# A change to a kernel

A Trainium2 kernel in raw Bass. Each change is traced through the code before it is run; then its result is given, and at the end why.

## The inputs

From the reference program:

~~~python
kernel_name = 'mk_lm_tower_d1_tok_ids512_r4_6e5a39'
~~~

The reference program's inputs, by name, type and shape:

~~~text
x: int32 [2, 1024]
mask_BS_i1_0: int32 [2, 1024]
itok_BS_0_999: int32 [2, 1024]
itok_BS_0_63: int32 [2, 1024]
mask_BS_i0_1: int32 [2, 1024]
mask_BS_b0_1: bool [2, 1024]
L0_tok_emb: float32 [128, 192]
L0_tok_Wq: float32 [2, 192, 192]
L0_tok_bq: float32 [2, 192]
L0_tok_Wk: float32 [2, 192, 192]
L0_tok_bk: float32 [2, 192]
L0_tok_Wv: float32 [2, 192, 192]
L0_tok_bv: float32 [2, 192]
L0_tok_Wo: float32 [2, 192, 192]
L0_tok_bo: float32 [2, 192]
L0_tok_W1: float32 [2, 768, 192]
L0_tok_b1: float32 [2, 768]
L0_tok_W2: float32 [2, 192, 768]
L0_tok_b2: float32 [2, 192]
L0_tok_g1: float32 [2, 192]
L0_tok_beta1: float32 [2, 192]
L0_tok_g2: float32 [2, 192]
L0_tok_beta2: float32 [2, 192]
L0_tok_gf: float32 [192]
L0_tok_betaf: float32 [192]
L0_tok_Wc: float32 [128, 192]
L0_tok_bc: float32 [128]
L0_attn_decay_logit: float32 [128]
L0_attn_W_out: float32 [128, 128]
L0_attn_b_out: float32 [128]
L0_attn_conv_w: float32 [128, 1, 5]
L0_attn_conv_b: float32 [128]
L0_attn_ln1_g: float32 [128]
L0_attn_ln1_b: float32 [128]
L0_attn_ln2_g: float32 [128]
L0_attn_ln2_b: float32 [128]
L0_attn_W1: float32 [256, 128]
L0_attn_b1: float32 [256]
L0_attn_W2: float32 [128, 256]
L0_attn_b2: float32 [128]
L0_ffn_Wg: float32 [128, 8]
L0_ffn_bg: float32 [8]
L0_ffn_W1: float32 [8, 128, 512]
L0_ffn_b1: float32 [8, 512]
L0_ffn_W2: float32 [8, 512, 128]
L0_ffn_b2: float32 [8, 128]
~~~

## The kernel

This version passes the check below. Parts that the changes do not touch are left out, as marked.

~~~python
from contextlib import ExitStack
import numpy as np
import concourse.bass as bass
from concourse import mybir
ALU = mybir.AluOpType
ACT = mybir.ActivationFunctionType
AX = mybir.AxisListType
F32 = mybir.dt.float32
BF16 = mybir.dt.bfloat16
F16 = mybir.dt.float16
I32 = mybir.dt.int32
U8 = mybir.dt.uint8
P = 128
B, T = 2, 1024
NB = T // P
CH = 512
NC = T // CH
BPC = CH // P
L, D, H, FF = 2, 192, 12, 768
DH = D // H
DLO, DHI = P, D - P
DM = 128
HID = 256
KC = 5
E, EH = 8, 512
EPS = 1e-5
# ... lines 27 to 40 left out
NT = (B * T + E * (P - 1)) // P
REGION = B * T + P
# ... lines 43 to 56 stand in the diff
ROW = U - LEAD
# ... lines 58 to 64 stand in the diff
        work_sems = []
        def sem(name, work=True):
            s = ctx.enter_context(nc.semaphore(name))
            if work:
                work_sems.append(s)
            return s
        ps = [ctx.enter_context(nc.psum_tensor(f"bank{i}", [P, CH], F32)) for i in range(8)]
# ... lines 72 to 92 left out
        idf = sb("idf", [P, P], F32)
# ... lines 94 to 96 left out
        colc = sb("colc", [P, 4], F32)
        bm = sb("bm", [P, D], F32)
        ones = sb("ones", [P, P], F32)
        onesb = sb("onesb", [P, P], BF16)
        epst = sb("epst", [P, 1], F32)
# ... lines 102 to 106 left out
        q0s = sb("q0s", [P, H, H], BF16)
# ... lines 108 to 128 left out
        cmv = sb("cmv", [P, 2, NB, 2], F32)
        cve = sb("cve", [P, 2, NB], F32)
        crs = sb("crs", [P, 2, NB], F32)
# ... lines 132 to 135 left out
        wos = sb("wos", [P, DM], F32)
        bo2s = sb("bo2s", [2, DM], F32)
        l12 = sb("l12", [P, 4], F32)
        aw1s = sb("aw1s", [P, HID], F32)
        ab1s = sb("ab1s", [P, 2], F32)
# ... lines 141 to 161 stand in the diff
                return layers.enter_context(nc.sbuf_tensor(name, shape, dt))
            stack = lsb("stack", [P, 2 * H, T], BF16)
# ... lines 164 to 167 left out
            hid = lsb("hid", [P, FF // P, CH], F32)
        h0 = sb("h0", [P, T], F32)
# ... lines 170 to 175 stand in the diff
            x1 = rsb("x1", T)
            st = rsb("st", T)
            d1 = rsb("d1", T)
# ... lines 179 to 198 stand in the diff
        pfull = hid[0:H, 0:4, :].rearrange("p (i a) b -> p i (a b)", i=2)
        padw = (ata[0:1, :], atb[0:1, :])
        arrive = sem("arrive", False)
        go = sem("go", False)
# ... lines 203 to 214 stand in the diff
        e_relu = sem("e_relu", False)
        ey_mm = sem("ey_mm", False)
        o_ready = sem("o_ready", False)
        dest_ready = sem("dest_ready", False)
        o_out = [sem(f"o_out{i}", False) for i in range(OBUF)]
# ... lines 220 to 227 left out
        dve_own = sem("dve_own")
# ... lines 229 to 280 left out
        z_ready = sem("z_ready")
        z_mm = sem("z_mm")
        ln_out = sem("ln_out")
# ... lines 284 to 289 left out
        c_rstd = sem("c_rstd")
# ... lines 291 to 293 left out
        lg_mm = sem("lg_mm")
        lg_sub = sem("lg_sub")
# ... lines 296 to 301 stand in the diff
        assert last - first + 1 == len(work_sems)
        ROUNDS = 1 + L + 1
        class Link:
            def __init__(self, eng, own):
                self.eng, self.own, self.count = eng, own, 0
            def link(self, ins):
                self.count += 1
                ins.then_inc(self.own, 1)
                self.eng.wait_ge(self.own, self.count)
# ... lines 311 to 316 left out
        class Stages:
            def __init__(self, eng):
                self.eng, self.count = eng, 0
            def meet(self):
                self.arrive()
                self.pass_()
# ... lines 323 to 325 left out
            def pass_(self):
                self.eng.wait_ge(stage, 4 * self.count)
# ... lines 328 to 338 left out
        def blk(n, k=1):
            return slice(n * P, (n + k) * P)
        def nat_bank(v):
            return ps[v % 4] if v < LEAD else ps[v % 2]
        def half(b):
            return slice(b * HH, (b + 1) * HH)
        consts = [
            (idf[:, :], ident), (bandf[:, :, :], band), (colc[:, :], cols), (embs[:, :], emb),
            (lfa[:, :], lnf[0:DLO, :]), (lfb[0:DHI, :], lnf[DLO:D, :]),
# ... lines 348 to 354 stand in the diff
        @block.sync
        def _(sp):
            def load_qkv(l):
                w = wqkv[bass.ds(l, 1), :, :].rearrange("o k n -> (o k) n")
# ... lines 359 to 377 left out
            with sp.Fori(0, B) as b:
                sp.dma_start(idsi, x[bass.ds(b, 1), :].to_broadcast([P, T])).then_inc(ids_in, 16)
                sp.dma_start(padu[:, :], pad[bass.ds(b, 1), :]).then_inc(pad_in, 16)
# ... lines 381 to 384 left out
                with sp.Fori(0, L) as l:
                    sp.dma_start(stack[R_BIAS:R_MAX, 0:H, :].rearrange("p h t -> p (h t)"), qrows).then_inc(rows_in, 16)
                    sp.dma_start(stack[R_MAX:K_ALL, H:2 * H, :].rearrange("p h t -> p (h t)"), krows).then_inc(rows_in, 16)
# ... lines 388 to 397 left out
                    load_qkv(1 - l)
# ... lines 399 to 435 stand in the diff
                                            pattern=[[1, D]], channel_multiplier=-DH))
            ch.link(nc.gpsimd.affine_select(out=bm[:, :], in_=bm[:, :], compare_op=ALU.is_ge, fill=0.0, base=DH - 1,
# ... lines 438 to 447 left out
            def rstd_of_half(j, w, c):
# ... lines 449 to 451 left out
                nc.gpsimd.tensor_tensor(crs[:, w, cb], cve[:, w, cb], colc[:, 3:4].to_broadcast([P, BPC]),
                                        ALU.pow).then_inc(c_rstd, 1)
            with pool.Fori(0, B) as b:
                end_round(pool, b * ROUNDS, True)
                with pool.Fori(0, L) as l:
# ... lines 457 to 459 left out
                    for s in range(U + 18):
                        u = s - 1
                        if 0 <= u < U and u % SHARE != SHARE - 1:
# ... lines 463 to 466 left out
                            nc.gpsimd.tensor_tensor(p2[:, u % RING, 0:w], p32[:, u % RING, 0:w], p1[:, u % RING, 0:w],
                                                    ALU.subtract).then_inc(p2_pool, 1)
                        n, r = divmod(s, H)
                        for g, at in ((0, 4), (1, 10)):
                            if r == at and n < NB:
# ... lines 472 to 478 left out
                                nc.gpsimd.tensor_tensor(
                                    pvt[:, g, 0, :, :], v0b[:, half(g), :],
                                    eg[:, n % 4, half(g)].unsqueeze(2).to_broadcast([P, HH, DH]),
                                    ALU.mult).then_inc(pvg_ready, 1)
# ... lines 483 to 492 left out
                for j in range(2 * NC):
                    rstd_of_half(j, *divmod(j, NC))
                sg.meet()
                for j in range(NB, 2 * NB):
                    rstd_of(j)
# ... lines 498 to 509 stand in the diff
            for i in range(NT):
                pool.wait_ge(dest_ready, i + 1)
                pool.wait_ge(o_ready, i + 1)
                nc.gpsimd.indirect_dma_start(
                    out=flat, out_offset=bass.IndirectOffsetOnAxis(ap=dest[:, i:i + 1], axis=0),
                    in_=ot[:, i % OBUF, :], in_offset=None, bounds_check=B * T - 1, oob_is_err=False).then_inc(o_out[i % OBUF], 16)
            for i in range(OBUF):
                pool.wait_ge(o_out[i], 16 * ((NT - 1 - i) // OBUF + 1))
        @block.scalar
        def _(act):
# ... lines 520 to 527 left out
            def norm_out(j, k, dst, gb):
                act.wait_ge(z_mm, j + 1)
# ... lines 530 to 532 left out
                ins.then_inc(ln_out, 1)
            def norm_out_d(n):
                act.wait_ge(z_mm, NB + n + 1)
                nc.scalar.activation(xn[:, 2 + n * P:2 + (n + 1) * P], ps[4 + n % 2][:, 0:P], ACT.Identity,
                                     bias=l12[:, 1:2], scale=l12[:, 0:1]).then_inc(ln_out, 1)
            with act.Fori(0, B) as b:
# ... lines 539 to 543 left out
                with act.Fori(0, L) as l:
                    sg.restart()
                    for n in range(NB):
                        act.wait_ge(qk_mm, n + 1)
                        nc.scalar.activation(nat[:, n, :, 0:DH],
                                             ps[n % 2][:, 0:2 * D].rearrange("p (h d) -> p h d", d=DH),
                                             ACT.Copy).then_inc(qk_p1, 1)
                        act.wait_ge(v_mm, n + 1)
                        nc.scalar.activation(vst[:, n, :, 0:DH],
                                             ps[2 + n % 2][:, 0:D].rearrange("p (h d) -> p h d", d=DH),
                                             ACT.Copy).then_inc(v_p1, 1)
# ... lines 555 to 557 left out
                        nc.scalar.activation(nat[:, n, H:2 * H, K_ROWS[1][0]:K_ROWS[1][0] + DH], r[:, H:2 * H, :],
                                             ACT.Copy).then_inc(qk_p2, 1)
                        act.wait_ge(v_res, n + 1)
                        nc.scalar.activation(vst[:, n, :, DH:2 * DH],
                                             resv[:, n % 2, :].rearrange("p (h d) -> p h d", d=DH),
                                             ACT.Copy).then_inc(v_p2, 1)
# ... lines 564 to 568 left out
                    for s in range(-LEAD, U + 18):
# ... lines 570 to 592 left out
                        if 0 <= s < U:
# ... lines 594 to 597 left out
                            nc.scalar.activation(p32[:, s % RING, 0:w], ps[2 + s % 3][:, 0:w], ACT.Exp).then_inc(p32_ready, 1)
                            nc.scalar.activation(p1[:, s % RING, 0:w], ps[2 + s % 3][:, 0:w], ACT.Exp).then_inc(p1_ready, 1)
                        for n in range(NB):
                            if s == H * (n + 1) + 9 + 1:
# ... lines 602 to 604 left out
                                nc.scalar.activation(atb[0:DHI, n * P + t0:(n + 1) * P],
                                                     ps[5][0:DHI, 2 * P + t0:3 * P], ACT.Copy).then_inc(at_copied, 1)
                    sg.meet()
                    act.wait_ge(wrest_in, 128)
                    for kind, i in SEQ_C:
# ... lines 610 to 614 left out
                        if kind == "hid":
                            act.wait_ge(h_mm, i + 1)
                            c, m = divmod(i, FF // P)
                            if c:
                                act.wait_ge(y_mm, NB + BPC)
                            nc.scalar.activation(hid[:, m, :], ps[6 + i % 2][:, :], ACT.Relu).then_inc(h_relu, 1)
# ... lines 621 to 626 left out
                nc.scalar.activation(dcol[:, 1:2], dcol[:, 0:1], ACT.Exp, scale=-1.0).then_inc(act_own, 1)
                sg.meet()
                for c in range(NC):
                    act.wait_ge(h_sums, c + 1)
                    nc.scalar.activation(h0[:, c * CH:(c + 1) * CH], ps[c][:, :], ACT.Copy).then_inc(h0_kept, 1)
# ... lines 632 to 634 left out
                for n in range(NB):
                    act.wait_ge(z_mm, 2 * NB + n + 1)
                    nc.scalar.activation(ht[:, blk(n)], ps[4 + n % 2][:, 0:P], ACT.Identity, bias=l12[:, 3:4],
                                         scale=l12[:, 2:3]).then_inc(ln_out, 1)
                sg.meet()
                for i in range(NC * 2):
                    c, m = divmod(i, 2)
                    act.wait_ge(g_mm, i + 1)
                    nc.scalar.activation(gl[:, m * T + c * CH:m * T + (c + 1) * CH], ps[6 + i % 2][:, :], ACT.Gelu,
                                         bias=ab1s[:, m:m + 1]).then_inc(g_ready, 1)
# ... lines 645 to 663 stand in the diff
            sg = Stages(dve)
# ... lines 665 to 670 stand in the diff
                if wait:
# ... lines 672 to 680 left out
            with dve.Fori(0, B) as b:
                ch.restart()
                dve.wait_ge(ids_in, 16)
                nc.vector.tensor_scalar(oneh, idsi, colc[:, 0:1], None, ALU.is_equal).then_inc(onehot_ready, 1)
# ... lines 685 to 692 left out
                with dve.Fori(0, L) as l:
# ... lines 694 to 696 left out
                    nc.vector.tensor_scalar(wqb[0:DHI + 1, 0:D], wqb[0:DHI + 1, 0:D], 0.25, None,
                                            ALU.mult).then_inc(glob_ready, 1)
                    for n in range(NB):
# ... lines 700 to 702 left out
                        nc.vector.tensor_tensor(r, heads(ps[n % 2][:, 0:2 * D]), nat[:, n, :, 0:DH],
                                                ALU.subtract).then_inc(qk_res, 1)
                        dve.wait_ge(v_p1, n + 1)
                        nc.vector.tensor_tensor(rv, heads(ps[2 + n % 2][:, 0:D]), vst[:, n, :, 0:DH],
                                                ALU.subtract).then_inc(v_res, 1)
# ... lines 708 to 865 left out
                for c in range(NC):
                    dve.wait_ge(c_rstd, c + 1)
# ... lines 868 to 871 left out
                for n in range(NB):
                    dve.wait_ge(c_rstd, NC + n // BPC + 1)
                    if n >= 2:
                        dve.wait_ge(z_mm, NB + n - 1)
                    c_normed(1, n, x1, zt[:, n % 2, 0:DM]).then_inc(z_ready, 1)
                sg.meet()
                ch.link(nc.vector.tensor_scalar(d1, xn[:, 2:2 + T], dcol[:, 2:3], None, ALU.mult))
                nc.vector.tensor_tensor_scan(st, dcol[:, 3:4].to_broadcast([P, T]), d1, 0.0, ALU.mult,
                                             ALU.add).then_inc(s_ready, 1)
                for k in range(NB + 1):
# ... lines 882 to 885 left out
                    if k >= 1:
                        n = k - 1
                        if n >= 2:
                            dve.wait_ge(z_mm, 2 * NB + n - 1)
                        normed(NB + n, x1[:, blk(n)], zt[:, n % 2, 0:DM]).then_inc(z_ready, 1)
                sg.meet()
                for c in range(NC):
# ... lines 893 to 895 left out
                    ch.link(nc.vector.tensor_tensor(trow[:, c * BPC:(c + 1) * BPC, DM:2 * DM],
                                                    h0[:, cs].rearrange("p (n m) -> p n m", m=DM),
                                                    x1[:, cs].rearrange("p (n m) -> p n m", m=DM), ALU.add))
                    for n in range(c * BPC, (c + 1) * BPC):
                        ins = nc.vector.bn_stats(cst[:, n, :], trow[:, n, DM:2 * DM])
                    ch.link(ins)
# ... lines 902 to 994 stand in the diff
                                                   xt[:, k % XBUF, DM:2 * DM], ALU.mult, ALU.add).then_inc(o_ready, 1)
        @block.tensor
        def _(pe):
# ... lines 998 to 1002 left out
            def ln_transpose(j, zc, width):
                pe.wait_ge(z_ready, zc + 1)
                if zc >= 2:
                    pe.wait_ge(ln_out, zc - 1)
# ... lines 1007 to 1010 left out
                ins.then_inc(z_mm, 1)
            with pe.Fori(0, B) as b:
# ... lines 1013 to 1190 left out
                for n in range(NB + 2):
                    if n < NB:
                        if n >= 4:
                            pe.wait_ge(z_ready, n - 3)
                        mm(ps[n % 4][:, 0:P], xa[:, blk(n)], idf[:, :], start=True, stop=True)
                        mm(ps[n % 4][:, P:D], xb[0:DHI, blk(n)], idf[0:DHI, 0:DHI], start=True, stop=True).then_inc(y_mm, 1)
# ... lines 1197 to 1214 left out
                for n in range(NB + 2):
                    if n < NB:
                        y = ps[n % 4][:, 0:DM]
                        if n >= 4:
                            pe.wait_ge(z_ready, 2 * NB + n - 3)
                            convolve(n)
                        mm(y, st[:, blk(n)], wos[:, :], start=False, stop=False)
                        mm(y, ones[0:2, :], bo2s[:, :], start=False, stop=True).then_inc(y_mm, 1)
# ... lines 1223 to 1231 left out
                for n in range(NB):
                    c = n // BPC
                    if n % BPC == 0:
                        pe.wait_ge(g_ready, 2 * (c + 1))
                    y = ps[c][:, blk(n % BPC)]
                    for m in range(2):
                        mm(y, gl[:, m * T + n * P:m * T + (n + 1) * P], aw2s[:, m, :], start=m == 0, stop=False)
# ... lines 1239 to 1264 stand in the diff
                if 1 <= i <= NT:
                    k = i - 1
# ... lines 1267 to 1274 stand in the diff
                    e = pe.value_load(toi[0:1, 0, k:k + 1], min_val=0, max_val=E - 1)
                    pe.wait_ge(e_relu, k + 1)
                    if k >= 2:
                        pe.wait_ge(o_ready, k - 1)
                    for m in range(EH // P):
                        ins = mm(ps[4 + k % 2][:, 0:DM], eht[:, k % 2, m, :],
                                 mw2s[:, bass.ds(e, 1), m, :].rearrange("p o m -> p (o m)"), start=m == 0, stop=m == EH // P - 1)
                    ins.then_inc(ey_mm, 1)
# ... lines 1283 to 1308 left out
def kernel(**inputs):
# ... lines 1310 to 1320 left out
        return _np.concatenate([w, r], axis=1)
    def row(v):
        return v.reshape(1, -1)
    def columns(*vs):
        return _np.stack(vs, axis=-1)
# ... lines 1326 to 1328 left out
    cols = _np.zeros((P, 4), _np.float32)
    cols[:, 0] = _np.arange(P)
    cols[0:NPIECE, 1] = 1.0
    cols[R_FULL:R_MAX, 2] = 1.0
# ... lines 1333 to 1345 stand in the diff
        "w2": _np.transpose(g[t + "W2"], (0, 2, 1)),
        "rw": _np.stack([_np.concatenate([eye, g[t + "b2"][l][None, :]]) for l in range(L)]),
# ... lines 1348 to 1350 left out
        "ident": _np.eye(P, dtype=_np.float32), "band": _np.stack([low, high], axis=1), "cols": cols,
        "decay": g[a + "decay_logit"].reshape(-1, 1), "convw": g[a + "conv_w"].reshape(DM, KC),
        "wout": g[a + "W_out"].T, "bo2": _np.stack([g[a + "b_out"], g[a + "conv_b"]]),
        "ln12": columns(*(g[a + n] for n in ("ln1_g", "ln1_b", "ln2_g", "ln2_b"))),
# ... lines 1355 to 1362 stand in the diff
    nc = _bacc.Bacc("TRN2", target_bir_lowering=False, num_devices=1)
    held, args = {}, []
    for name, v in arrays.items():
        v = _np.ascontiguousarray(v)
# ... lines 1367 to 1373 left out
~~~

## The check

Each version is built for the chip and then run in the instruction-level simulator with its race detector on. The run must end, and the outputs must be finite and agree with the reference within bounds. A version can fail by a data race, a semaphore race, a deadlock, NaN or inf, wrong values, a read of memory that it has not written, or a refusal by the build. The simulator fills memory that was never written with NaN and refuses most reads of bytes that still belong to an earlier tile.

## Change 1, to the kernel above

~~~diff
--- before.py
+++ after.py
@@ -43,14 +43,15 @@
 ROWS = E * REGION
 RW = 2 * DM + 2
 NO_TOKEN = float(1 << 30)
-XBUF, OBUF = 4, 4
-RT_BEFORE, RT_BASE = 0, P
-RT_AGAIN = RT_BASE + E
-RT_STARTS = RT_AGAIN + E * NB
+XBUF, WBUF, OBUF = 4, 3, 4
+WB = EH + EH // P + DM
+RT_BASE = 0
+RT_STARTS = RT_BASE + E
 RT_TILE = RT_STARTS + B * NB
 RT_E = RT_TILE + NT
 RT_TOKEN = RT_E + E
-RT_WIDTH = RT_TOKEN + NB
+RT_PREFER = RT_TOKEN + NB
+RT_WIDTH = RT_PREFER + E
 SHARE = 6
 RING = 6
 U = NB * H
@@ -58,7 +59,7 @@
 def window(n):
     return [m for m in (n - 1, n, n + 1) if 0 <= m < NB]
 def program(nc, x, pad, emb, wqkv, wo, w1, w2, rw, lnl, lnf, wc, ident, band, cols, decay, convw, wout, bo2,
-            ln12, aw1, ab1, aw2, ab2, wg, bg, mw1, mb1, mw2, mb2, route, qrows, krows, out):
+            ln12, aw1, ab1, aw2, ab2, wg, bg, mwb, mw2, mb2, route, earlier, qrows, krows, out):
     with ExitStack() as ctx:
         def sb(name, shape, dt):
             return ctx.enter_context(nc.sbuf_tensor(name, shape, dt))
@@ -141,21 +142,23 @@
         aw2s = sb("aw2s", [P, 2, DM], F32)
         ab2s = sb("ab2s", [1, DM], F32)
         wgs = sb("wgs", [P, E], F32)
-        bgs = sb("bgs", [1, E], F32)
+        bgs = sb("bgs", [P, E], F32)
         rts = sb("rts", [P, RT_WIDTH], F32)
-        before = rts[:, RT_BEFORE:RT_BEFORE + P]
         base_of = rts[:, RT_BASE:RT_BASE + E]
-        again = rts[:, RT_AGAIN:RT_AGAIN + E * NB]
         starts = rts[:, RT_STARTS:RT_STARTS + B * NB]
         tile_no = rts[:, RT_TILE:RT_TILE + NT]
         e_no = rts[:, RT_E:RT_E + E]
         token = rts[:, RT_TOKEN:RT_TOKEN + NB]
-        gt = sb("gt", [P, 6, NB, E], F32)
-        gs = sb("gs", [P, 4, NB], F32)
-        seen = sb("seen", [P, E], F32)
-        rk = sb("rk", [P, 4, E * NB], F32)
+        prefer = rts[:, RT_PREFER:RT_PREFER + E]
+        before = sb("before", [P, P], BF16)
+        gt = sb("gt", [P, 5, NB, E], F32)
+        gs = sb("gs", [P, 3, NB], F32)
+        selb = sb("selb", [P, NB + 1, E], BF16)
+        rnk = sb("rnk", [P, 2, NB, E], F32)
+        seenb = sb("seenb", [P, E], F32)
         slotf = sb("slotf", [P, NB], F32)
         slot = sb("slot", [P, NB], I32)
+        zrow = sb("zrow", [P, RW], F32)
         xn = sb("xn", [P, T + KC - 1], F32)
         with ExitStack() as layers:
             def lsb(name, shape, dt):
@@ -170,6 +173,12 @@
         xm = sb("xm", [P, T], F32)
         trow = sb("trow", [P, NB, RW], F32)
         mw2s = sb("mw2s", [P, E, EH // P, DM], F32)
+        mwbs = sb("mwbs", [P, E, WB], F32)
+        tiles = sb("tiles", [P, 5, E], F32)
+        tmp = sb("tmp", [P, NT * E], F32)
+        tof = sb("tof", [P, 5, NT], F32)
+        toi = sb("toi", [P, 3, NT], I32)
+        tail = sb("tail", [P, E], I32)
         with ExitStack() as retention:
             def rsb(name, width):
                 return retention.enter_context(nc.sbuf_tensor(name, [P, width], F32))[:, :]
@@ -179,20 +188,12 @@
             gl = rsb("gl", 2 * T)
             ht = rsb("ht", T)
         xt = sb("xt", [P, XBUF, RW], F32)
-        w1t = sb("w1t", [P, XBUF, EH], F32)
-        b1t = sb("b1t", [P, XBUF, EH // P], F32)
-        b2t = sb("b2t", [P, XBUF, DM], F32)
+        wt = sb("wt", [P, WBUF, WB], F32)
         xtt = sb("xtt", [P, 2, P], F32)
         eht = sb("eht", [P, 2, EH // P, P], F32)
         yt = sb("yt", [P, 2, DM], F32)
         ot = sb("ot", [P, OBUF, DM], F32)
-        tiles = sb("tiles", [P, 4, E], F32)
-        tmp = sb("tmp", [P, NT * E], F32)
-        tof = sb("tof", [P, 5, NT], F32)
-        toi = sb("toi", [P, 3, NT], I32)
         dest = sb("dest", [P, NT], I32)
-        tail = sb("tail", [P, E], I32)
-        zrow = sb("zrow", [P, RW], F32)
         xs = nc.dram_tensor("xs", [ROWS, RW], F32, kind="Internal").ap()
         idsi = hid[:, 0:2, :].rearrange("p a b -> p (a b)").bitcast(I32)
         oneh = hid[:, 2:4, :].rearrange("p a b -> p (a b)")
@@ -203,12 +204,9 @@
         spare = sem("spare", False)
         const_in = sem("const_in", False)
         setup = sem("setup", False)
-        scattered = sem("scattered", False)
-        table_ready = sem("table_ready", False)
-        tail_ready = sem("tail_ready", False)
-        tail_out = sem("tail_out", False)
         moe_own = sem("moe_own", False)
         xt_in = [sem(f"xt_in{i}", False) for i in range(XBUF)]
+        w_copied = sem("w_copied", False)
         xt_mm = sem("xt_mm", False)
         xt_copied = sem("xt_copied", False)
         e_mm = sem("e_mm", False)
@@ -296,6 +294,9 @@
         lg_exp = sem("lg_exp")
         sel_ready = sem("sel_ready")
         rank_mm = sem("rank_mm")
+        scattered = sem("scattered")
+        tail_ready = sem("tail_ready")
+        tail_out = sem("tail_out")
         slot_ready = sem("slot_ready")
         mw_in = sem("mw_in")
         first, last = min(s.num for s in work_sems), max(s.num for s in work_sems)
@@ -348,7 +349,7 @@
             (wca[:, :], wc[0:DLO, :]), (wcb[0:DHI + 1, :], wc[DLO:D + 1, :]),
             (dcol[:, 0:1], decay), (cw[:, :], convw), (wos[:, :], wout), (bo2s[:, :], bo2),
             (l12[:, :], ln12), (aw1s[:, :], aw1), (ab1s[:, :], ab1), (aw2s[:, :, :], aw2), (ab2s[:, :], ab2),
-            (wgs[:, :], wg), (bgs[:, :], bg), (rts[:, :], route),
+            (wgs[:, :], wg), (bgs[:, :], bg.to_broadcast([P, E])), (rts[:, :], route), (before[:, :], earlier),
         ]
         early = 10
         block = ctx.enter_context(nc.Block())
@@ -399,37 +400,31 @@
                     sp.wait_ge(wqkv_in, 32)
                     sp.wait_ge(wrest_in, 128)
                     end_round(sp, b * ROUNDS + 1 + l)
+                sp.dma_start(mwbs[:, :, 0:EH + EH // P], mwb).then_inc(mw_in, 16)
                 sp.dma_start(mw2s[:, :, :, :], mw2).then_inc(mw_in, 16)
-                sp.wait_ge(mw_in, 16)
+                sp.dma_start(mwbs[:, :, EH + EH // P:WB], mb2.unsqueeze(0).to_broadcast([P, E, DM])).then_inc(mw_in, 16)
+                sp.wait_ge(mw_in, 48)
+                sp.wait_ge(tail_ready, 1)
+                for e in range(E):
+                    row = sp.value_load(tail[0:1, e:e + 1], min_val=0, max_val=ROWS - P)
+                    sp.dma_start(xs[bass.ds(row, P), :], zrow[:, :]).then_inc(tail_out, 16)
+                sp.wait_ge(tail_out, 16 * E)
+                sp.wait_ge(scattered, 16 * NB)
                 end_round(sp, b * ROUNDS + 1 + L)
-            sp.wait_ge(tail_ready, 1)
-            for e in range(E):
-                row = sp.value_load(tail[0:1, e:e + 1], min_val=0, max_val=ROWS - P)
-                sp.dma_start(xs[bass.ds(row, P), :], zrow[:, :]).then_inc(tail_out, 16)
-            sp.wait_ge(tail_out, 16 * E)
-            sp.wait_ge(scattered, 16 * B * NB)
-            sp.wait_ge(table_ready, 1)
             for i in range(NT):
-                e = sp.value_load(toi[0:1, 0, i:i + 1], min_val=0, max_val=E - 1)
                 row = sp.value_load(toi[0:1, 1, i:i + 1], min_val=0, max_val=ROWS - P)
                 if i >= XBUF:
                     sp.wait_ge(xt_mm, i - XBUF + 1)
-                    sp.wait_ge(e_relu, i - XBUF + 1)
                     sp.wait_ge(o_ready, i - XBUF + 1)
                     sp.wait_ge(dest_ready, i - XBUF + 1)
                 sp.dma_start(xt[:, i % XBUF, :], xs[bass.ds(row, P), :]).then_inc(xt_in[i % XBUF], 16)
-                sp.dma_start(w1t[:, i % XBUF, :],
-                             mw1[bass.ds(e, 1), :, :].rearrange("o k n -> (o k) n")).then_inc(xt_in[i % XBUF], 16)
-                sp.dma_start(b1t[:, i % XBUF, :],
-                             mb1[bass.ds(e, 1), :, :].rearrange("o k n -> (o k) n")).then_inc(xt_in[i % XBUF], 16)
-                sp.dma_start(b2t[:, i % XBUF, :],
-                             mb2[bass.ds(e, 1), :].to_broadcast([P, DM])).then_inc(xt_in[i % XBUF], 16)
         @block.gpsimd
         def _(pool):
             ch = Link(pool, pool_own)
             sg = Stages(pool)
             for t, value in ((xb[DHI:DHI + 1, :], 1.0), (atb[DHI:DHI + 1, :], 1.0), (ones[:, :], 1.0), (onesb[:, :], 1.0),
-                             (q0s[:, :, :], 0.0), (epst[:, :], EPS), (xn[:, :], 0.0), (bm[:, :], 1.0), (seen[:, :], 0.0),
+                             (q0s[:, :, :], 0.0), (epst[:, :], EPS), (xn[:, :], 0.0), (bm[:, :], 1.0), (zrow[:, :], 0.0),
+                             (selb[:, :, :], 0.0),
                              (vst[:, :, :, 3 * DH:VW], 1.0)):
                 ch.link(nc.gpsimd.memset(t, value))
             ch.link(nc.gpsimd.affine_select(out=bm[:, :], in_=bm[:, :], compare_op=ALU.is_ge, fill=0.0, base=0,
@@ -498,12 +493,12 @@
                 sg.meet()
                 for c in range(NC):
                     rstd_of_half(2 * NC + c, 0, c)
-                sg.meet()
-                pool.wait_ge(slot_ready, 1)
-                for n in range(NB):
-                    nc.gpsimd.indirect_dma_start(
-                        out=xs[:, :], out_offset=bass.IndirectOffsetOnAxis(ap=slot[:, n:n + 1], axis=0),
-                        in_=trow[:, n, :], in_offset=None).then_inc(scattered, 16)
+                for c in range(NC):
+                    pool.wait_ge(slot_ready, c + 1)
+                    for n in range(c * BPC, (c + 1) * BPC):
+                        nc.gpsimd.indirect_dma_start(
+                            out=xs[:, :], out_offset=bass.IndirectOffsetOnAxis(ap=slot[:, n:n + 1], axis=0),
+                            in_=trow[:, n, :], in_offset=None).then_inc(scattered, 16)
                 sg.meet()
                 end_round(pool, b * ROUNDS + 1 + L, True)
             flat = out.rearrange("b t m -> (b t) m")
@@ -645,19 +640,27 @@
                 for n in range(NB):
                     act.wait_ge(z_mm, 3 * NB + n + 1)
                     nc.scalar.activation(xm[:, blk(n)], ps[4 + n % 2][:, 0:P], ACT.Copy).then_inc(ln_out, 1)
-                sg.meet()
-                act.wait_ge(lg_sub, 1)
-                nc.scalar.activation(gt[:, 2, :, :], gt[:, 1, :, :], ACT.Exp).then_inc(lg_exp, 1)
+                for c in range(NC):
+                    act.wait_ge(lg_sub, c + 1)
+                    hb = slice(c * BPC, (c + 1) * BPC)
+                    nc.scalar.activation(gt[:, 2, hb, :], gt[:, 1, hb, :], ACT.Exp).then_inc(lg_exp, 1)
                 sg.meet()
                 end_round(act, b * ROUNDS + 1 + L)
-            for i in range(NT):
-                act.wait_ge(e_mm, i + 1)
-                if i >= 2:
-                    act.wait_ge(ey_mm, i - 1)
-                for m in range(EH // P):
-                    ins = nc.scalar.activation(eht[:, i % 2, m, :], ps[2 + i % 2][:, blk(m)], ACT.Relu,
-                                               bias=b1t[:, i % XBUF, m:m + 1])
-                ins.then_inc(e_relu, 1)
+            for i in range(NT + 1):
+                if i < NT:
+                    act.wait_ge(xt_mm, i + 1)
+                    if i >= 2:
+                        act.wait_ge(e_mm, i - 1)
+                    nc.scalar.activation(xtt[:, i % 2, :], ps[i % 2][:, 0:P], ACT.Copy).then_inc(xt_copied, 1)
+                if i >= 1:
+                    k = i - 1
+                    act.wait_ge(e_mm, k + 1)
+                    if k >= 2:
+                        act.wait_ge(ey_mm, k - 1)
+                    for m in range(EH // P):
+                        ins = nc.scalar.activation(eht[:, k % 2, m, :], ps[2 + k % 2][:, blk(m)], ACT.Relu,
+                                                   bias=wt[:, k % WBUF, EH + m:EH + m + 1])
+                    ins.then_inc(e_relu, 1)
         @block.vector
         def _(dve):
             ch = Link(dve, dve_own)
@@ -665,6 +668,7 @@
             dve.wait_ge(const_in, 16 * len(consts))
             for k in range(KC):
                 nc.vector.tensor_scalar(diag[:, k, :], idf[:, :], cw[:, k:k + 1], None, ALU.mult)
+            nc.vector.tensor_copy(seenb[:, :], base_of)
             dve.drain().then_inc(setup, 1)
             dve.wait_ge(setup, 5)
             def stats(j, src, wait=True):
@@ -902,93 +906,92 @@
                     for n in range(c * BPC, (c + 1) * BPC):
                         ins = nc.vector.bn_aggr(cmv[:, 0, n, :], cst[:, n, :])
                     ins.then_inc(c_stats, 1)
-                for n in range(NB):
-                    dve.wait_ge(c_rstd, 2 * NC + n // BPC + 1)
-                    nc.vector.tensor_scalar(trow[:, n, 0:DM], trow[:, n, DM:2 * DM], cmv[:, 0, n, 0:1], crs[:, 0, n:n + 1],
-                                            ALU.subtract, ALU.mult).then_inc(z_ready, 1)
-                sg.meet()
-                dve.wait_ge(lg_mm, 1)
-                ch.link(nc.vector.tensor_copy(gt[:, 0, :, :], ps[0][:, 0:NB * E].rearrange("p (n e) -> p n e", e=E)))
-                ch.link(nc.vector.tensor_reduce(gs[:, 0, :], gt[:, 0, :, :], AX.X, ALU.max))
-                top = gs[:, 0, :].unsqueeze(2).to_broadcast([P, NB, E])
-                nc.vector.tensor_tensor(gt[:, 1, :, :], gt[:, 0, :, :], top, ALU.subtract).then_inc(lg_sub, 1)
-                ch.link(nc.vector.tensor_tensor(gt[:, 3, :, :], gt[:, 0, :, :], top, ALU.is_equal))
-                for e in range(E):
-                    ins = nc.vector.tensor_scalar(gt[:, 4, :, e], gt[:, 3, :, e], float(E - e), None, ALU.mult)
-                ch.link(ins)
-                ch.link(nc.vector.tensor_reduce(gs[:, 1, :], gt[:, 4, :, :], AX.X, ALU.max))
-                nc.vector.tensor_tensor(gt[:, 5, :, :], gt[:, 4, :, :],
-                                        gs[:, 1, :].unsqueeze(2).to_broadcast([P, NB, E]), ALU.is_equal).then_inc(sel_ready, 1)
-                by_e = "p (e n) -> p e n"
+                    dve.wait_ge(c_rstd, 2 * NC + c + 1)
+                    for n in range(c * BPC, (c + 1) * BPC):
+                        nc.vector.tensor_scalar(trow[:, n, 0:DM], trow[:, n, DM:2 * DM], cmv[:, 0, n, 0:1],
+                                                crs[:, 0, n:n + 1], ALU.subtract, ALU.mult).then_inc(z_ready, 1)
                 nc.vector.tensor_copy(trow[:, :, 2 * DM + 1].bitcast(I32), token)
-                dve.wait_ge(lg_exp, 1)
-                ch.link(nc.vector.tensor_reduce(gs[:, 2, :], gt[:, 2, :, :], AX.X, ALU.add))
-                nc.vector.reciprocal(trow[:, :, 2 * DM], gs[:, 2, :])
-                dve.wait_ge(rank_mm, 1)
-                inside = ps[1][:, 0:NB * E].rearrange("p (n e) -> p e n", e=E)
-                counts = ps[1][:, NB * E:2 * NB * E].rearrange("p (n e) -> p e n", e=E)
-                cnt, cum, at = (rk[:, i, :].rearrange(by_e, n=NB) for i in range(3))
-                ch.link(nc.vector.tensor_copy(cnt, counts))
-                ch.link(nc.vector.tensor_tensor(rk[:, 3, 0:E], cnt[:, :, 0], seen[:, :], ALU.add))
-                ch.link(nc.vector.tensor_tensor(at, inside, cnt, ALU.subtract))
-                ch.link(nc.vector.tensor_copy(cnt[:, :, 0], rk[:, 3, 0:E]))
-                ch.link(nc.vector.tensor_tensor_scan(rk[:, 1, :], again, rk[:, 0, :], 0.0, ALU.mult, ALU.add))
-                ch.link(nc.vector.tensor_tensor(at, at, cum, ALU.add))
-                ch.link(nc.vector.tensor_tensor(at, at, base_of.unsqueeze(2).to_broadcast([P, E, NB]), ALU.add))
-                ch.link(nc.vector.tensor_tensor(at, at, gt[:, 5, :, :].rearrange("p n e -> p e n"), ALU.mult))
-                ch.link(nc.vector.tensor_reduce(slotf[:, :], rk[:, 2, :].rearrange("p (e n) -> p n e", n=NB), AX.X, ALU.add))
-                nc.vector.tensor_copy(seen[:, :], cum[:, :, NB - 1])
                 nc.vector.tensor_scalar(token, token, float(T), None, ALU.add)
-                nc.vector.tensor_copy(slot[:, :], slotf[:, :]).then_inc(slot_ready, 1)
-                sg.meet()
+                def each(t):
+                    return t.unsqueeze(1).to_broadcast([P, BPC, E])
+                for c in range(NC):
+                    hb = slice(c * BPC, (c + 1) * BPC)
+                    g = [gt[:, i, hb, :] for i in range(5)]
+                    dve.wait_ge(lg_mm, c + 1)
+                    ch.link(nc.vector.tensor_tensor(
+                        g[0], ps[2][:, c * BPC * E:(c + 1) * BPC * E].rearrange("p (n e) -> p n e", e=E), each(bgs[:, :]),
+                        ALU.add))
+                    ch.link(nc.vector.tensor_reduce(gs[:, 0, hb], g[0], AX.X, ALU.max))
+                    top = gs[:, 0, hb].unsqueeze(2).to_broadcast([P, BPC, E])
+                    ch.link(nc.vector.tensor_tensor(g[3], g[0], top, ALU.is_equal))
+                    ch.link(nc.vector.tensor_tensor(g[4], g[3], each(prefer), ALU.mult))
+                    ch.link(nc.vector.tensor_reduce(gs[:, 1, hb], g[4], AX.X, ALU.max))
+                    nc.vector.tensor_tensor(selb[:, hb, :], g[4], gs[:, 1, hb].unsqueeze(2).to_broadcast([P, BPC, E]),
+                                            ALU.is_equal).then_inc(sel_ready, 1)
+                    nc.vector.tensor_tensor(g[1], g[0], top, ALU.subtract).then_inc(lg_sub, 1)
+                    dve.wait_ge(lg_exp, c + 1)
+                    ch.link(nc.vector.tensor_reduce(gs[:, 2, hb], g[2], AX.X, ALU.add))
+                    nc.vector.reciprocal(trow[:, hb, 2 * DM], gs[:, 2, hb])
+                    dve.wait_ge(rank_mm, c + 1)
+                    ch.link(nc.vector.tensor_tensor(
+                        rnk[:, 0, hb, :], ps[3][:, c * BPC * E:(c + 1) * BPC * E].rearrange("p (n e) -> p n e", e=E),
+                        each(seenb[:, :]), ALU.add))
+                    ch.link(nc.vector.tensor_tensor(rnk[:, 1, hb, :], rnk[:, 0, hb, :], selb[:, hb, :], ALU.mult))
+                    ch.link(nc.vector.tensor_reduce(slotf[:, hb], rnk[:, 1, hb, :], AX.X, ALU.add))
+                    nc.vector.tensor_copy(slot[:, hb], slotf[:, hb]).then_inc(slot_ready, 1)
+                ch.link(nc.vector.tensor_tensor(seenb[:, :], ps[3][:, NB * E:(NB + 1) * E], seenb[:, :], ALU.add))
+                nc.vector.tensor_copy(tail[:, :], seenb[:, :]).then_inc(tail_ready, 1)
+                ch.link(nc.vector.tensor_tensor(tiles[:, 4, :], seenb[:, :], base_of, ALU.subtract))
+                count = tiles[:, 4, :]
+                over = tmp[:, 0:E * B * NB].rearrange("p (e k) -> p e k", e=E)
+                ch.link(nc.vector.tensor_tensor(over, count.unsqueeze(2).to_broadcast([P, E, B * NB]),
+                                                starts.unsqueeze(1).to_broadcast([P, E, B * NB]), ALU.is_gt))
+                ch.link(nc.vector.tensor_reduce(tiles[:, 0, :], over, AX.X, ALU.add))
+                ch.link(nc.vector.memset(tiles[:, 3, :], 1.0))
+                ch.link(nc.vector.tensor_tensor_scan(tiles[:, 1, :], tiles[:, 3, :], tiles[:, 0, :], 0.0, ALU.mult, ALU.add))
+                ch.link(nc.vector.tensor_tensor(tiles[:, 2, :], tiles[:, 1, :], tiles[:, 0, :], ALU.subtract))
+                by_tile = tmp[:, :].rearrange("p (i e) -> p i e", e=E)
+                def each_tile(t):
+                    return t.unsqueeze(2).to_broadcast([P, NT, E])
+                def each_e(t):
+                    return t.unsqueeze(1).to_broadcast([P, NT, E])
+                ch.link(nc.vector.tensor_scalar(tof[:, 1, :], tile_no, tiles[:, 1, E - 1:E], None, ALU.min))
+                ch.link(nc.vector.tensor_tensor(by_tile, each_tile(tof[:, 1, :]), each_e(tiles[:, 1, :]), ALU.is_gt))
+                ch.link(nc.vector.tensor_reduce(tof[:, 0, :], by_tile, AX.X, ALU.add))
+                ch.link(nc.vector.tensor_copy(toi[:, 0, :], tof[:, 0, :]))
+                ch.link(nc.vector.tensor_tensor(by_tile, each_tile(tof[:, 0, :]), each_e(e_no), ALU.is_equal))
+                ch.link(nc.vector.tensor_tensor(by_tile, by_tile, each_e(tiles[:, 2, :]), ALU.mult))
+                ch.link(nc.vector.tensor_reduce(tof[:, 4, :], by_tile, AX.X, ALU.add))
+                ch.link(nc.vector.tensor_tensor(tof[:, 1, :], tof[:, 1, :], tof[:, 4, :], ALU.subtract))
+                ch.link(nc.vector.tensor_scalar(tof[:, 1, :], tof[:, 1, :], -1.0, float(P), ALU.add, ALU.mult))
+                ch.link(nc.vector.scalar_tensor_tensor(tof[:, 2, :], tof[:, 0, :], float(REGION), tof[:, 1, :], ALU.mult,
+                                                       ALU.add))
+                ch.link(nc.vector.tensor_copy(toi[:, 1, :], tof[:, 2, :]))
+                ch.link(nc.vector.tensor_tensor(by_tile, each_tile(tof[:, 0, :]), each_e(e_no), ALU.is_equal))
+                ch.link(nc.vector.tensor_tensor(by_tile, by_tile, each_e(count), ALU.mult))
+                ch.link(nc.vector.tensor_reduce(tof[:, 3, :], by_tile, AX.X, ALU.add))
+                ch.link(nc.vector.tensor_tensor(tof[:, 4, :], tile_no, tof[:, 4, :], ALU.subtract))
+                ch.link(nc.vector.tensor_scalar(tof[:, 4, :], tof[:, 4, :], -1.0, float(P), ALU.add, ALU.mult))
+                ch.link(nc.vector.tensor_tensor(tof[:, 3, :], tof[:, 3, :], tof[:, 4, :], ALU.subtract))
+                ch.link(nc.vector.tensor_scalar(tof[:, 3, :], tof[:, 3, :], colc[:, 0:1], NO_TOKEN, ALU.is_le, ALU.mult))
+                nc.vector.tensor_copy(toi[:, 2, :], tof[:, 3, :])
                 end_round(dve, b * ROUNDS + 1 + L)
             mo = Link(dve, moe_own)
-            mo.link(nc.vector.memset(zrow[:, :], 0.0))
-            mo.link(nc.vector.tensor_tensor(tiles[:, 3, :], seen[:, :], base_of, ALU.add))
-            nc.vector.tensor_copy(tail[:, :], tiles[:, 3, :]).then_inc(tail_ready, 1)
-            over = tmp[:, 0:E * B * NB].rearrange("p (e k) -> p e k", e=E)
-            mo.link(nc.vector.tensor_tensor(over, seen[:, :].unsqueeze(2).to_broadcast([P, E, B * NB]),
-                                            starts.unsqueeze(1).to_broadcast([P, E, B * NB]), ALU.is_gt))
-            mo.link(nc.vector.tensor_reduce(tiles[:, 0, :], over, AX.X, ALU.add))
-            mo.link(nc.vector.memset(tiles[:, 3, :], 1.0))
-            mo.link(nc.vector.tensor_tensor_scan(tiles[:, 1, :], tiles[:, 3, :], tiles[:, 0, :], 0.0, ALU.mult, ALU.add))
-            mo.link(nc.vector.tensor_tensor(tiles[:, 2, :], tiles[:, 1, :], tiles[:, 0, :], ALU.subtract))
-            by_tile = tmp[:, :].rearrange("p (i e) -> p i e", e=E)
-            def each_tile(t):
-                return t.unsqueeze(2).to_broadcast([P, NT, E])
-            def each_e(t):
-                return t.unsqueeze(1).to_broadcast([P, NT, E])
-            mo.link(nc.vector.tensor_scalar(tof[:, 1, :], tile_no, tiles[:, 1, E - 1:E], None, ALU.min))
-            mo.link(nc.vector.tensor_tensor(by_tile, each_tile(tof[:, 1, :]), each_e(tiles[:, 1, :]), ALU.is_gt))
-            mo.link(nc.vector.tensor_reduce(tof[:, 0, :], by_tile, AX.X, ALU.add))
-            mo.link(nc.vector.tensor_copy(toi[:, 0, :], tof[:, 0, :]))
-            mo.link(nc.vector.tensor_tensor(by_tile, each_tile(tof[:, 0, :]), each_e(e_no), ALU.is_equal))
-            mo.link(nc.vector.tensor_tensor(by_tile, by_tile, each_e(tiles[:, 2, :]), ALU.mult))
-            mo.link(nc.vector.tensor_reduce(tof[:, 4, :], by_tile, AX.X, ALU.add))
-            mo.link(nc.vector.tensor_tensor(tof[:, 1, :], tof[:, 1, :], tof[:, 4, :], ALU.subtract))
-            mo.link(nc.vector.tensor_scalar(tof[:, 1, :], tof[:, 1, :], -1.0, float(P), ALU.add, ALU.mult))
-            mo.link(nc.vector.scalar_tensor_tensor(tof[:, 2, :], tof[:, 0, :], float(REGION), tof[:, 1, :], ALU.mult, ALU.add))
-            nc.vector.tensor_copy(toi[:, 1, :], tof[:, 2, :]).then_inc(table_ready, 1)
-            mo.link(nc.vector.tensor_tensor(by_tile, each_tile(tof[:, 0, :]), each_e(e_no), ALU.is_equal))
-            mo.link(nc.vector.tensor_tensor(by_tile, by_tile, each_e(seen[:, :]), ALU.mult))
-            mo.link(nc.vector.tensor_reduce(tof[:, 3, :], by_tile, AX.X, ALU.add))
-            mo.link(nc.vector.tensor_tensor(tof[:, 4, :], tile_no, tof[:, 4, :], ALU.subtract))
-            mo.link(nc.vector.tensor_scalar(tof[:, 4, :], tof[:, 4, :], -1.0, float(P), ALU.add, ALU.mult))
-            mo.link(nc.vector.tensor_tensor(tof[:, 3, :], tof[:, 3, :], tof[:, 4, :], ALU.subtract))
-            mo.link(nc.vector.tensor_scalar(tof[:, 3, :], tof[:, 3, :], colc[:, 0:1], NO_TOKEN, ALU.is_le, ALU.mult))
-            mo.link(nc.vector.tensor_copy(toi[:, 2, :], tof[:, 3, :]))
-            for i in range(NT + 1):
+            for i in range(NT + 2):
                 if i < NT:
+                    e = dve.value_load(toi[0:1, 0, i:i + 1], min_val=0, max_val=E - 1)
+                    if i >= WBUF:
+                        dve.wait_ge(e_relu, i - WBUF + 1)
+                    nc.vector.tensor_copy(wt[:, i % WBUF, :],
+                                          mwbs[:, bass.ds(e, 1), :].rearrange("p o n -> p (o n)")).then_inc(w_copied, 1)
                     dve.wait_ge(xt_mm, i + 1)
-                    if i >= 2:
-                        dve.wait_ge(e_mm, i - 1)
-                    nc.vector.tensor_copy(xtt[:, i % 2, :], ps[i % 2][:, 0:P]).then_inc(xt_copied, 1)
                     nc.vector.tensor_tensor(dest[:, i:i + 1], xt[:, i % XBUF, RW - 1:RW].bitcast(I32), toi[:, 2, i:i + 1],
                                             ALU.bitwise_or).then_inc(dest_ready, 1)
-                if i >= 1:
-                    k = i - 1
+                if i >= 2:
+                    k = i - 2
                     dve.wait_ge(ey_mm, k + 1)
-                    mo.link(nc.vector.tensor_tensor(yt[:, k % 2, :], ps[4 + k % 2][:, 0:DM], b2t[:, k % XBUF, :], ALU.add))
+                    mo.link(nc.vector.tensor_tensor(yt[:, k % 2, :], ps[4 + k % 2][:, 0:DM], wt[:, k % WBUF, WB - DM:WB],
+                                                    ALU.add))
                     if k >= OBUF:
                         dve.wait_ge(o_out[k % OBUF], 16 * (k // OBUF))
                     nc.vector.scalar_tensor_tensor(ot[:, k % OBUF, :], yt[:, k % 2, :], xt[:, k % XBUF, 2 * DM:2 * DM + 1],
@@ -1239,26 +1242,35 @@
                     ins = mm(y, ones[0:1, :], ab2s[:, :], start=False, stop=True)
                     if n % BPC == BPC - 1:
                         ins.then_inc(mlp_mm, 1)
-                for n in range(NB):
-                    pe.wait_ge(z_ready, 3 * NB + n + 1)
-                    if n >= 2:
-                        pe.wait_ge(ln_out, 3 * NB + n - 1)
-                    nc.tensor.transpose(ps[4 + n % 2][:, 0:P], trow[:, n, 0:DM], idf[:, :]).then_inc(z_mm, 1)
-                sg.meet()
-                for n in range(NB):
-                    mm(ps[0][:, n * E:(n + 1) * E], xm[:, blk(n)], wgs[:, :], start=True, stop=False)
-                    ins = mm(ps[0][:, n * E:(n + 1) * E], ones[0:1, :], bgs[:, :], start=False, stop=True)
-                ins.then_inc(lg_mm, 1)
-                pe.wait_ge(sel_ready, 1)
-                sel = gt[:, 5, :, :].rearrange("p n e -> p (n e)")
-                mm(ps[1][:, 0:NB * E], before, sel, start=True, stop=True)
-                mm(ps[1][:, NB * E:2 * NB * E], ones[:, :], sel, start=True, stop=True).then_inc(rank_mm, 1)
+                for n in range(NB + 1):
+                    if n < NB:
+                        pe.wait_ge(z_ready, 3 * NB + n + 1)
+                        if n >= 2:
+                            pe.wait_ge(ln_out, 3 * NB + n - 1)
+                        nc.tensor.transpose(ps[4 + n % 2][:, 0:P], trow[:, n, 0:DM], idf[:, :]).then_inc(z_mm, 1)
+                    if n >= 1:
+                        k = n - 1
+                        pe.wait_ge(ln_out, 3 * NB + k + 1)
+                        ins = mm(ps[2][:, k * E:(k + 1) * E], xm[:, blk(k)], wgs[:, :], start=True, stop=True)
+                        if k % BPC == BPC - 1:
+                            ins.then_inc(lg_mm, 1)
+                def groups(a, z):
+                    return ps[3][:, a * E:z * E]
+                def again(m, k):
+                    return selb[:, m:m + 1, :].to_broadcast([P, k, E])
+                for c in range(NC):
+                    pe.wait_ge(sel_ready, c + 1)
+                    a, z = c * BPC, (c + 1) * BPC + c
+                    ins = mm(groups(a, z), before[:, :], selb[:, a:z, :].rearrange("p n e -> p (n e)"), start=True, stop=False)
+                    for m in range(z - 1):
+                        lo = max(m + 1, a)
+                        ins = mm(groups(lo, z), onesb[:, :], again(m, z - lo), start=False, stop=m == z - 2)
+                    ins.then_inc(rank_mm, 1)
                 sg.meet()
                 end_round(pe, b * ROUNDS + 1 + L)
-            pe.wait_ge(table_ready, 1)
             for i in range(NT + 2):
                 if i < NT:
-                    pe.wait_ge(xt_in[i % XBUF], 64 * (i // XBUF + 1))
+                    pe.wait_ge(xt_in[i % XBUF], 16 * (i // XBUF + 1))
                     if i >= 2:
                         pe.wait_ge(xt_copied, i - 1)
                     nc.tensor.transpose(ps[i % 2][:, 0:P], xt[:, i % XBUF, 0:DM], idf[:, :]).then_inc(xt_mm, 1)
@@ -1267,8 +1279,9 @@
                     pe.wait_ge(xt_copied, k + 1)
                     if k >= 2:
                         pe.wait_ge(e_relu, k - 1)
+                    pe.wait_ge(w_copied, k + 1)
                     for m in range(EH // P):
-                        ins = mm(ps[2 + k % 2][:, blk(m)], w1t[:, k % XBUF, blk(m)], xtt[:, k % 2, :], start=True, stop=True)
+                        ins = mm(ps[2 + k % 2][:, blk(m)], wt[:, k % WBUF, blk(m)], xtt[:, k % 2, :], start=True, stop=True)
                     ins.then_inc(e_mm, 1)
                 if i >= 2:
                     k = i - 2
@@ -1333,13 +1346,12 @@
     cols[:, 3] = -0.5
     eye = _np.eye(D, dtype=_np.float32)
     route = _np.zeros((P, RT_WIDTH), _np.float32)
-    route[:, RT_BEFORE:RT_BEFORE + P] = p < q
     route[:, RT_BASE:RT_BASE + E] = REGION * _np.arange(E)
-    route[:, RT_AGAIN:RT_AGAIN + E * NB] = _np.arange(E * NB) % NB != 0
     route[:, RT_STARTS:RT_STARTS + B * NB] = P * _np.arange(B * NB)
     route[:, RT_TILE:RT_TILE + NT] = _np.arange(1, NT + 1)
     route[:, RT_E:RT_E + E] = _np.arange(E)
     route[:, RT_TOKEN:RT_TOKEN + NB] = P * _np.arange(NB)[None, :] + _np.arange(P)[:, None]
+    route[:, RT_PREFER:RT_PREFER + E] = E - _np.arange(E)
     arrays = {
         "x": g["x"], "pad": g["mask_BS_b0_1"].view(_np.int32), "emb": g[t + "emb"],
         "wqkv": cat(["Wq", "Wk", "Wv"], ["bq", "bk", "bv"]), "wo": cat(["Wo"], ["bo"]), "w1": cat(["W1"], ["b1"]),
@@ -1355,8 +1367,9 @@
         "aw1": g[a + "W1"].T, "ab1": g[a + "b1"].reshape(2, P).T,
         "aw2": g[a + "W2"].T.reshape(2, P, DM).transpose(1, 0, 2), "ab2": row(g[a + "b2"]),
         "wg": g[f + "Wg"], "bg": row(g[f + "bg"]),
-        "mw1": g[f + "W1"], "mb1": g[f + "b1"].reshape(E, EH // P, P).transpose(0, 2, 1),
+        "mwb": _np.concatenate([g[f + "W1"].transpose(1, 0, 2), g[f + "b1"].reshape(E, EH // P, P).transpose(2, 0, 1)], axis=2),
         "mw2": g[f + "W2"].reshape(E, EH // P, P, DM).transpose(2, 0, 1, 3), "mb2": g[f + "b2"], "route": route,
+        "earlier": (p < q).astype(_mybir.dt.np(_mybir.dt.bfloat16)),
         "qrows": _np.repeat([[1], [1], [0], [0]], H * T, axis=1).astype(_mybir.dt.np(_mybir.dt.bfloat16)),
         "krows": _np.ones((3, H * T), _mybir.dt.np(_mybir.dt.bfloat16)),
     }
~~~

### Trace

**Step 1. Hunks in order.**
- Constants: `WBUF=3`, `WB = EH + EH//P + DM` = 512+4+128 = 644. The route columns are laid out again and gain `RT_PREFER`.
- Arguments: `mwb` and `earlier` replace `mw1` and `mb1`.
- SBUF: `bgs` [P,E]; new `before` (bf16), `selb`, `rnk`, `seenb`, `mwbs`, `wt`. `tiles`, `tmp`, `tof`, `toi`, `tail` and `zrow` move to before the retention stack. `w1t`, `b1t` and `b2t` go.
- Semaphores: `scattered`, `tail_ready` and `tail_out` become work semaphores; `table_ready` goes; `w_copied` comes.
- Sync: three weight loads, and tail zeroing inside each round; one DMA per expert tile.
- Pool: new memsets; scatter by halves; one `sg.meet()` removed.
- ACT: exp by halves, one `sg.meet()` removed; the expert loop also copies `xtt`.
- DVE: routing by halves into `selb`, ranks from `ps[3]`, tables inside the round; the `sg.meet()` lines change; expert loop of NT+2 trips.
- PE: logits in `ps[2]`, ranks in `ps[3]`, one `sg.meet()` removed; `xt_in` step 64 becomes 16.
- Host: the matching arrays.

**Step 2. Route table and new operands.** The offsets start with base 0..7, then starts 8..23. NT = (2048+8·127)//128 = 23, so tile is 24..46, e 47..54, token 55..62, prefer 63..70. The host writes every one. `prefer` = 8−e equals the old `float(E - e)`. `mwb` is [128,8,516], which matches `mwbs[:, :, 0:516]`; `mb2` fills 516:644. `bg.to_broadcast([P, E])` matches `bgs`. `before` and `selb` are both bf16, and 0/1 are exact. These agree.

**Step 3. Ranks.** For c=0, a=0 and z=4: the start matmul covers groups 0..3, then m=0,1,2 add to groups 1..3, 2..3, 3..3; m=2 has stop. Group 3 receives counts of blocks 0,1,2 plus earlier rows of block 3, as required. For c=1, a=4 and z=9: start covers 4..8, and m=0..7 add with lo=4,4,4,4,5,6,7,8. Group 8 gets blocks 0..7 in all, its own `selb` block being memset zero. The second start clears the written-bits of the whole bank but not its data, as the Trainium skill's PSUM page says, and groups 0..3 are finished. PE writes c=1 only after `sel_ready` 2, and DVE issues that after `ch.link` on its read of groups 0..3. That closes the `ps[3]` question.

**Step 4. Slots and tails.** `seenb` starts as `base_of` and takes group 8 each round. `slot` is base plus rank for the chosen expert. The tail row is at most e·2176+2048, so its 128 zero rows stay inside the region. Do batch 1's scatters race with batch 0's zero rows? Sync waits `tail_out` 16·8 and `scattered` 16·8 before `end_round`, so the rounds separate them. Within a round the scattered rows lie below the tail. With all three work semaphores waited to their full count, no late increment crosses the clear.

**Step 5. Logits bank.** PE increments `lg_mm` after k=3, then writes `ps[2][:, 32:64]` for k=4..7. DVE waits `lg_mm` 1 and reads `ps[2][:, 0:32]`. Does anything hold PE back during that read? Its waits are on `z_ready`, all 32 of which DVE has already issued, and on `ln_out` from ACT. Nothing orders k=4..7 against the read. The bytes are disjoint but the bank and quadrants are the same; the PSUM page calls such simultaneous access a collision whatever the columns. This is a possible bank conflict, dependent on timing and on whether the detector works by bank.

**Step 6. Stages, the removed meets.** `pass_` waits `self.eng.wait_ge(stage, 4 * self.count)`, and there are four users: pool, ACT, DVE and PE. Every one must call `meet` equally often. Counting the tail of the round after the half-wise convolution norm, in the version before:
- Pool: after `rstd_of_half(j, ...)`, after `rstd_of(j)`, after `rstd_of_half(2 * NC + c, ...)`, after the scatters. Four.
- DVE: after `c_normed`, after `normed`, after the `trow` norms, after `slot_ready`. Four.

In the version after:
- Pool: the third is gone, the one after the scatters stays. Three.
- ACT: after the `norm_out_d` loop, after the `ht` activations, and after the `lg_exp` loop. Three.
- PE: the one after the transposes is gone, the one after `rank_mm` stays.
- DVE: after `c_normed` and after `normed`. The hunk has two `-sg.meet()` lines and no added one. From the `trow` norms the code runs through the half loop, the tables and `nc.vector.tensor_copy(toi[:, 2, :], tof[:, 3, :])` straight to `end_round(dve, ...)`. Two.

**Step 7. Can something make up the missing arrival?** The body of `arrive` (323-325) and of `end_round` are left out. `end_round(dve, b * ROUNDS + 1 + L)` does not take `sg`, and the same call stood beside a final `meet` on DVE while the counts were 4 and 4. The hidden parts of the DVE round are unchanged, so they cannot supply one arrival more. If the count at the last meet is k, pool, ACT and PE arrive there and wait for 4k. DVE has arrived k−1 times, leaving `stage` at 4k−1. DVE goes into `end_round`, whose release needs the other engines, and they never reach theirs. Sync likewise ends in `end_round`. The next round's DVE meets cannot fill the gap, since they lie behind that barrier. This happens in round b=0 on every schedule.

**Step 8. Work before the stuck point.** Do the pieces before the last meet complete? `sel_ready` 1 precedes `lg_sub` 1, ACT answers with `lg_exp` 1, and PE gives `rank_mm` 1 independently. Pool gets `slot_ready` 1 and 2; Sync gets `tail_ready` 1. No cycle lies earlier. The exp reads `gt[:, 1, hb]` after `lg_sub`, and DVE writes the other half next, so no overlap.

**Step 9. Expert loop.** `wt` slot i%3 is rewritten after `e_relu` i−2, which covers PE's and ACT's reads of trip i−3; the bias read by DVE's linked add at k=i−3 comes earlier in its own order. `eht` for k waits `ey_mm` k−1. ACT's copy of `xtt` at i waits `e_mm` i−1, freeing slot i%2. PE's wait of 16 per tile matches the single DMA left. No cycle appears here, though the loop is not reached.

**Step 10. Weighing.** The missing DVE arrival at the final stage stops pool, ACT and PE in the first round whatever the timing. The shared bank `ps[2]` is met a little earlier but only on an overlapping schedule and a bank-wise detector, so it ranks second. The forecast is a hang.

Verdict before the run: it deadlocks (chance of passing: 4 in 100).

### Result

The version failed with a data race.

~~~text
PsumBankConflict: PSUM bank conflict (core 0): PE WRITE(bank2) and the earlier DVE READ(bank2) both use PSUM bank 2, partitions 0-31, and nothing orders them: the earlier instruction is DVE instruction #1008 and engine PE is only synchronized with DVE instructions through #1003.
Prior Instruction I-3542 : DVE TensorTensor wait:S[lg_mm]>=1 out=[dt.float32@gt_set:[[320, 128], [1, 32]]] in=[dt.float32@bank2_set:[[512, 128], [1, 32]], dt.float32@bgs_set:[[8, 128], [0, 4], [1, 8]]] op=AluOpType.add  update:S[dve_own]++1
Current Instruction I-6737 :  PE Matmult wait:S[ln_out]>=29 out=[dt.float32@bank2_set+32:[[512, 128], [1, 8]]] in=[dt.float32@wgs_set:[[8, 128], [1, 8]], dt.float32@xm_set+512:[[1024, 128], [1, 128]]] start_tensor_calc=True stop_tensor_calc=True tile_size=(128, 128) tile_position=(0, 0) 
~~~

## Trying a fix

Step 5 found it: DVE #1008 reads `bank2` after `lg_mm` 1, while PE, ordered only through #1003, writes k=4 at `bank2`+32. The second half needs another bank, in writer and reader. Step 6's missing DVE `sg.meet()` lay behind it and must be supplied too.

~~~diff
--- before.py
+++ after.py
@@ -920,5 +920,5 @@
                     dve.wait_ge(lg_mm, c + 1)
                     ch.link(nc.vector.tensor_tensor(
-                        g[0], ps[2][:, c * BPC * E:(c + 1) * BPC * E].rearrange("p (n e) -> p n e", e=E), each(bgs[:, :]),
+                        g[0], ps[2 + 4 * c][:, c * BPC * E:(c + 1) * BPC * E].rearrange("p (n e) -> p n e", e=E), each(bgs[:, :]),
                         ALU.add))
                     ch.link(nc.vector.tensor_reduce(gs[:, 0, hb], g[0], AX.X, ALU.max))
@@ -976,4 +976,5 @@
                 ch.link(nc.vector.tensor_scalar(tof[:, 3, :], tof[:, 3, :], colc[:, 0:1], NO_TOKEN, ALU.is_le, ALU.mult))
                 nc.vector.tensor_copy(toi[:, 2, :], tof[:, 3, :])
+                sg.meet()
                 end_round(dve, b * ROUNDS + 1 + L)
             mo = Link(dve, moe_own)
@@ -1252,5 +1253,5 @@
                         k = n - 1
                         pe.wait_ge(ln_out, 3 * NB + k + 1)
-                        ins = mm(ps[2][:, k * E:(k + 1) * E], xm[:, blk(k)], wgs[:, :], start=True, stop=True)
+                        ins = mm(ps[2 + 4 * (k // BPC)][:, k * E:(k + 1) * E], xm[:, blk(k)], wgs[:, :], start=True, stop=True)
                         if k % BPC == BPC - 1:
                             ins.then_inc(lg_mm, 1)
~~~

The halves now use banks 2 and 6, apart from the ranks in bank 3 and the transposes in banks 4 and 5. At k=4 PE has waited for `z_ready` and `ln_out` of this stage, behind every earlier DVE or ACT read of bank 6, the Gelu included. The added `sg.meet()` gives DVE three closing meets like the others. The left-out barrier code and the expert loop, not yet run, remain the risk; a pass is likely. Chance of passing: 80 in 100.

The patched version failed with a semaphore race.

~~~text
SemaphoreRace: Pool (I-1265) drains, which waits for semaphore $202 scattered to reach 256, the software DGE's count for the DMAs it queued on it, but the semaphore is at 128 after being decremented or cleared without a dma_reset: on hardware Pool is still waiting (dma_reset the semaphore before clearing it).
~~~

### A second try, on top of the first

The bank conflict and the missing stage arrival are gone; a fault that they hid now shows. Each round queues NB = 8 Pool scatters of 16, so two rounds make the software DGE's own count 256. The change declares `scattered` as a work semaphore, and work semaphores are likely cleared at a round's end; after that clear only the second round's 128 remain, while Pool's drain I-1265 still expects 256. The line that sets it off is `scattered = sem("scattered")`. The repair tried here keeps that count running: the semaphore goes back among the uncleared ones, outside the contiguous work range, and Sync waits for 16 * B * NB once after both rounds. `tail_ready` is a compute count and `tail_out` belongs to Sync's DMAs, and `o_out` is already uncleared, so no other printed place has the slip.

~~~diff
--- before.py
+++ after.py
@@ -205,4 +205,5 @@
         const_in = sem("const_in", False)
         setup = sem("setup", False)
+        scattered = sem("scattered", False)
         moe_own = sem("moe_own", False)
         xt_in = [sem(f"xt_in{i}", False) for i in range(XBUF)]
@@ -295,5 +296,4 @@
         sel_ready = sem("sel_ready")
         rank_mm = sem("rank_mm")
-        scattered = sem("scattered")
         tail_ready = sem("tail_ready")
         tail_out = sem("tail_out")
@@ -410,6 +410,6 @@
                     sp.dma_start(xs[bass.ds(row, P), :], zrow[:, :]).then_inc(tail_out, 16)
                 sp.wait_ge(tail_out, 16 * E)
-                sp.wait_ge(scattered, 16 * NB)
                 end_round(sp, b * ROUNDS + 1 + L)
+            sp.wait_ge(scattered, 16 * B * NB)
             for i in range(NT):
                 row = sp.value_load(toi[0:1, 1, i:i + 1], min_val=0, max_val=ROWS - P)
~~~

With no clear, `scattered` reaches 128 and then 256, matching Pool's drains and the final wait before any tile load. Pool's drain, likely in its `meet`, holds the reuse of `trow` and `slot` as in the version before. `tail_out` still keeps the first round's zero rows ahead of the second round's scatters, and other rows are disjoint. The work range stays contiguous. The expert loop, perhaps not yet reached, is the remaining risk. Chance of passing: 85 in 100.

The patched version passed the check.

The run confirms the three edits of the first try and the uncleared `scattered` together; the patched version was not run on a chip. The patch cures both reported faults. It gives up Sync's wait for each round's scatters; that rounds stay apart rests on Pool's drain, whose place in `meet` the try guessed, as those lines are left out. The clear of `scattered`, which the try also guessed, fits the second message, which says "decremented or cleared". The added `sg.meet()` was never run alone, so its hang is not proven.

## Why change 1 failed

The deciding rule stands in the message and in the Trainium skill's PSUM page: order is needed per bank and quadrant, so disjoint columns do not help. The earlier kernel read `ps[0]` only after one `lg_mm`, raised after all eight blocks, so no logits write of that round could follow. On a chip an overlap would raise `PSUM_COLLISION` and could corrupt the read; overlap is possible, not certain.

The second rule comes from the second message: the software DGE keeps its own running count of the DMAs queued on a semaphore, and a clear without a `dma_reset` leaves Pool's drain waiting for a value that the semaphore no longer reaches. Waiting for the full count before the clear does not help. The earlier kernel declared `sem("scattered", False)` and waited once for `16 * B * NB`, so both counts kept the same total.

The trace in hindsight. Step 5 found the exact pair, but step 10 ranked it below the hang as needing "an overlapping schedule and a bank-wise detector". The check asks for order, not for actual overlap, and the message shows that its race detector works by PSUM bank. Step 5 had already shown that no order exists, which makes the report certain. Both instructions also precede the last `sg.meet()`, as step 10 half admits with "met a little earlier".

The hang of steps 6 and 7 was never run: the first run stopped at the conflict, and the first try mended both at once. The printed counts, three meets on pool and ACT against two on DVE, make it likely. Step 3's closure of the rank bank holds, as the patched version passes with the ranks unchanged.

Step 4 asked whether a late increment could cross the clear of `scattered`, and its full wait does rule that out. It did not ask whether the software DGE's own count follows the clear, which is the fault of the second run.

To carry over. When a single completion count over a shared PSUM bank is split into halves, check whether the producer's next write to that bank and its quadrants waits for the consumer's read of the first half. If nothing orders them, rank the conflict by program position, ahead of a hang at a later barrier. When a semaphore of software DGE DMAs moves among those cleared each round, check also that the DGE's own count is reset with it.
